# A change to a kernel

A Trainium2 kernel in raw Bass. Each change is traced through the code before it is run; then its result is given, and at the end why.

## The inputs

From the reference program:

~~~python
kernel_name = 'mk_flamingo_gated_d4_seqx_r4_61c94e'
~~~

The reference program's inputs, by name, type and shape:

~~~text
x: float32 [2, 1024, 256]
ctx_1024: float32 [2, 154, 256]
mask_BxS2_bk0: bool [2, 154]
g_xattn: float32 [4]
g_ffn: float32 [4]
L0_xattn_w_q: float32 [256, 256]
L0_xattn_w_k: float32 [256, 256]
L0_xattn_w_v: float32 [256, 256]
L0_ffn_Wr: float32 [256, 8]
L0_ffn_W1: float32 [8, 256, 1024]
L0_ffn_b1: float32 [8, 1024]
L0_ffn_W2: float32 [8, 1024, 256]
L0_ffn_b2: float32 [8, 256]
L1_xattn_ln_x_g: float32 [256]
L1_xattn_ln_x_b: float32 [256]
L1_xattn_ln_l_g: float32 [256]
L1_xattn_ln_l_b: float32 [256]
L1_xattn_q_gamma: float32 [64]
L1_xattn_k_gamma: float32 [64]
L1_xattn_W_q: float32 [256, 256]
L1_xattn_W_kv: float32 [256, 512]
L1_xattn_W_out: float32 [256, 256]
L1_xattn_b_out: float32 [256]
L1_ffn_W1: float32 [8, 256, 512]
L1_ffn_b1: float32 [8, 512]
L1_ffn_W3: float32 [8, 256, 512]
L1_ffn_b3: float32 [8, 512]
L1_ffn_W2: float32 [8, 512, 256]
L1_ffn_b2: float32 [8, 256]
L1_ffn_Wg: float32 [256, 8]
L1_ffn_bg: float32 [8]
L1_ffn_Wf: float32 [256, 256]
L1_ffn_bf: float32 [256]
L2_xattn_w_sim: float32 [768]
L2_xattn_b_sim: float32 [1]
L2_xattn_W_qv: float32 [1024, 256]
L2_xattn_b_qv: float32 [256]
L2_ffn_gate_w: float32 [8, 256]
L2_ffn_gate_b: float32 [8]
L2_ffn_rms_w: float32 [8]
L2_ffn_w1: float32 [8, 256, 512]
L2_ffn_b1: float32 [8, 512]
L2_ffn_w2: float32 [8, 512, 256]
L2_ffn_b2: float32 [8, 256]
L3_xattn_ln_g: float32 [256]
L3_xattn_ln_b: float32 [256]
L3_xattn_Wq: float32 [256, 1024]
L3_xattn_Wkv: float32 [256, 2048]
L3_xattn_Wm: float32 [256, 1024]
L3_xattn_Wo: float32 [1024, 256]
L3_xattn_bo: float32 [256]
L3_ffn_wg: float32 [32, 256]
L3_ffn_w1: float32 [32, 256, 256]
L3_ffn_w2: float32 [32, 256, 256]
L3_ffn_w3: float32 [32, 256, 256]
L3_ffn_sw1: float32 [256, 256]
L3_ffn_sw2: float32 [256, 256]
L3_ffn_sw3: float32 [256, 256]
~~~

## The kernel

This version passes the check below. Parts that the changes do not touch are left out, as marked.

~~~python
from contextlib import ExitStack, contextmanager
import concourse.bass as bass
from concourse import mybir
F32 = mybir.dt.float32
F32R = mybir.dt.float32r
I32 = mybir.dt.int32
U32 = mybir.dt.uint32
ALU = mybir.AluOpType
ACT = mybir.ActivationFunctionType
AX = mybir.AxisListType
P = 128
BATCH, SEQ, D = 2, 1024, 256
# ... lines 13 to 22 left out
    def __init__(self, engine, sem, first=0):
        self.engine, self.sem, self.first, self.n = engine, sem, first, 0
# ... lines 25 to 47 left out
def row_statistics(dve, chip, sem, first, source, twice=False):
# ... lines 49 to 55 left out
def aggregate(dve, sem, first, stats, mean, inv_std, small, twice=False):
# ... lines 57 to 96 left out
    def sb(name, shape, dtype=F32):
        return stack.enter_context(nc.sbuf_tensor(f"{stage}_{name}", shape, dtype))
# ... lines 99 to 101 left out
    def sem(name):
        semaphores.append(nc.alloc_semaphore(name=f"{stage}_{name}"))
        return semaphores[-1]
# ... lines 105 to 113 left out
        sb, _, _ = scope(nc, stack, "chip", clear=False)
# ... lines 115 to 125 left out
        self.before = sb("before", [P, P])
# ... lines 127 to 131 left out
def setup(nc, chip, I):
    with ExitStack() as stack:
        sb, psum, sem = scope(nc, stack, "setup")
# ... lines 135 to 139 left out
        def _(sp):
# ... lines 141 to 144 left out
            sp.dma_start(chip.gates[:, 0:4], I["g_xattn"].partition_broadcast(P)).then_inc(loaded, 16)
            sp.dma_start(chip.gates[:, 4:8], I["g_ffn"].partition_broadcast(P)).then_inc(loaded, 16)
# ... lines 147 to 177 left out
def l0_attention(nc, chip, I):
    with ExitStack() as stack:
        sb, psum, sem = scope(nc, stack, "l0a")
# ... lines 181 to 282 left out
        def _(dve):
# ... lines 284 to 295 left out
            def run(i, more):
# ... lines 297 to 305 left out
                for u in range(BATCH):
                    t = i + u * BATCH_TILES
                    step = Steps(dve, dve_steps, i * 6 + 3 * u)
                    step(dve.reciprocal(factor[:, u:u + 1], total[:, u:u + 1]))
# ... lines 310 to 315 left out
def spread(ap, n):
    return ap.unsqueeze(2).to_broadcast([ap.shape[0], ap.shape[1], n])
# ... lines 318 to 374 left out
def show_slots(dve, step, sem, place, slot, lane, column, lanes, columns, ids, at_column, of_token, at_lane):
# ... lines 376 to 379 left out
    step(dve.tensor_tensor(at_column, spread(column, width), columns.unsqueeze(1).to_broadcast([P, entries, width]), ALU.is_equal))
    step(dve.tensor_tensor(of_token, at_column, spread(ids, width), ALU.mult))
    for n in range(0, entries, TABLE_CHUNK):
        dve.tensor_tensor(at_lane[:, n:n + TABLE_CHUNK, :], spread(lane[:, n:n + TABLE_CHUNK], P),
                          lanes.unsqueeze(1).to_broadcast([P, TABLE_CHUNK, P]), ALU.is_equal).then_inc(sem, 1)
# ... lines 385 to 391 left out
def token_table(dve, step, sums, own, spare, table):
    step(dve.scalar_tensor_tensor(spare, sums, 0.0, own.to_broadcast([P, sums.shape[1]]), ALU.is_equal, ALU.mult))
# ... lines 394 to 419 left out
def mean_offsets(dve, step, chip, offset, p_sums):
    experts = offset.shape[2]
    step(dve.tensor_tensor(offset, spread(chip.mean[:], experts), p_sums.unsqueeze(1).to_broadcast([P, TILES, experts]), ALU.mult))
def l0_ffn(nc, chip, I):
# ... lines 424 to 431 left out
    with ExitStack() as stack:
        sb, psum, sem = scope(nc, stack, "l0f")
# ... lines 434 to 458 left out
        (loaded, b_loaded, b2_loaded, zeroed, rows_kept, constants, norm_steps, b1_turned, b1_kept, routed, exped, chose, ranked, route_steps,
         lanes_shown, inverted, tabled, placed, x_loaded, x_turned, x_kept, h_done, h_kept, y_done, y_kept, y_stored, added, y_free, passed) = (sem(n) for n in (
            "loaded", "b_loaded", "b2_loaded", "zeroed", "rows_kept", "constants", "norm_steps", "b1_turned", "b1_kept", "routed", "exped", "chose", "ranked",
            "route_steps", "lanes_shown", "inverted", "tabled", "placed", "x_loaded", "x_turned", "x_kept", "h_done", "h_kept", "y_done", "y_kept",
            "y_stored", "added", "y_free", "passed"))
# ... lines 464 to 471 left out
        def _(sp):
# ... lines 473 to 482 left out
            sp.dma_start(b2[:], I["L0_ffn_b2"].partition_broadcast(P)).then_inc(b2_loaded, 16)
# ... lines 484 to 530 left out
        def _(pe):
# ... lines 532 to 538 left out
            invert_slots(pe, p_route[:, 384:384 + SLOT_TILES], at_lane[:], of_token[:], lanes_shown).then_inc(inverted, 1)
# ... lines 540 to 549 left out
            with pe.Fori(0, E // 2) as i:
                for u in range(2):
                    pe.wait_ge(w_loaded[u], i * 32 + 32)
                    pe.sem_inc(passed, 1)
# ... lines 554 to 592 left out
        def _(dve):
# ... lines 594 to 608 left out
            step(dve.reciprocal(weight[:], weight[:]))
# ... lines 610 to 621 left out
            dve.wait_ge(inverted, 1)
# ... lines 623 to 643 left out
def l1_ffn(nc, chip, I):
# ... lines 645 to 651 left out
    with ExitStack() as stack:
        sb, psum, sem = scope(nc, stack, "l1f")
# ... lines 654 to 684 left out
        (loaded, b_loaded, b2_loaded, zeroed, rows_kept, constants, norm_steps, b_turned, b_kept, routed, exped, chose,
         ranked, route_steps, lanes_shown, inverted, placed, x_loaded, x_turned, x_kept, h_done, h3_kept, h13_kept,
         h_kept, y_done, y_kept, y_stored, all_stored, y_free, passed, mix_steps, mixed_turned, mixed_kept, out_done,
         added, biased) = (sem(n) for n in (
            "loaded", "b_loaded", "b2_loaded", "zeroed", "rows_kept", "constants", "norm_steps", "b_turned", "b_kept",
            "routed", "exped", "chose", "ranked", "route_steps", "lanes_shown", "inverted", "placed", "x_loaded",
            "x_turned", "x_kept", "h_done", "h3_kept", "h13_kept", "h_kept", "y_done", "y_kept", "y_stored",
            "all_stored", "y_free", "passed", "mix_steps", "mixed_turned", "mixed_kept", "out_done", "added", "biased"))
# ... lines 693 to 705 left out
        def _(sp):
            sp.dma_start(wg[:], I["L1_ffn_Wg"].rearrange("(c p) e -> p c e", p=P)).then_inc(loaded, 16)
            sp.dma_start(bg[:], I["L1_ffn_bg"].partition_broadcast(P)).then_inc(loaded, 16)
            for n, b in enumerate(("L1_ffn_b1", "L1_ffn_b3")):
                sp.dma_start(b13_rows[n * E * FC:(n + 1) * E * FC, :], I[b].rearrange("e (c p) -> (e c) p", p=P)).then_inc(b_loaded, 16)
            sp.dma_start(gbf[:], I["L1_ffn_bf"].partition_broadcast(P)).then_inc(b2_loaded, 16)
            sp.dma_start(b2[:], I["L1_ffn_b2"].partition_broadcast(P)).then_inc(b2_loaded, 16)
# ... lines 713 to 770 left out
        def _(pe):
# ... lines 772 to 778 left out
            invert_slots(pe, p_route[:, 384:384 + SLOT_TILES], at_lane[:], of_token[:], lanes_shown).then_inc(inverted, 1)
# ... lines 780 to 789 left out
            with pe.Fori(0, E // 2) as i:
                for u in range(2):
                    pe.wait_ge(w_loaded[u], i * 48 + 48)
                    pe.sem_inc(passed, 1)
# ... lines 794 to 861 left out
        def _(dve):
# ... lines 863 to 870 left out
            step(dve.tensor_tensor(logits[:], logits[:], bg[:].unsqueeze(1).to_broadcast([P, TILES, E]), ALU.add))
# ... lines 872 to 881 left out
            step(dve.reciprocal(total[:], total[:]))
            step(dve.tensor_tensor(weight[:], weight[:], total[:].unsqueeze(1).to_broadcast([P, K, TILES]), ALU.mult))
# ... lines 884 to 894 left out
            dve.wait_ge(inverted, 1)
            step(dve.tensor_copy(signed[:], p_route[:, 384:384 + SLOT_TILES]))
            step(dve.scalar_tensor_tensor(padding[:], signed[:], 0.0, own[:].to_broadcast([P, SLOT_TILES]), ALU.is_equal, ALU.mult))
# ... lines 898 to 913 left out
            for t in range(0, TILES, 4):
                dve.tensor_tensor(chip.x[:, t:t + 4, :], chip.x[:, t:t + 4, :], gbf[:].unsqueeze(1).to_broadcast([P, 4, D]), ALU.add
# ... lines 916 to 952 left out
def l2_attention(nc, chip, I):
    with ExitStack() as stack:
        sb, psum, sem = scope(nc, stack, "l2a")
# ... lines 956 to 983 left out
        def _(sp):
            sp.dma_start(wsim_rows[:], I["L2_xattn_w_sim"].rearrange("(c p) -> c p", p=P)).then_inc(loaded, 16)
            sp.dma_start(b_sim[:], I["L2_xattn_b_sim"].rearrange("(a d) -> a d", a=1)).then_inc(loaded, 16)
            sp.dma_start(b_qv[:], I["L2_xattn_b_qv"].partition_broadcast(P)).then_inc(loaded, 16)
# ... lines 988 to 1121 left out
        def _(pool):
            pool.wait_ge(gb_made, 1)
            for i in range(STEPS):
                pool.wait_ge(staged, 2 * i + 2)
                pool.tensor_tensor(pair(chip.x, i), pair(chip.x, i), b_qv[:].unsqueeze(1).to_broadcast([P, BATCH, D]), ALU.add
# ... lines 1127 to 1134 left out
        def _(dve):
# ... lines 1136 to 1146 left out
            def scale(i):
                dve.wait_ge(exped, 2 * i + 2)
                step = Steps(dve, scaled, 2 * i)
                step(dve.reciprocal(factor[:, i % 2, :], total[:, i % 2, :]))
# ... lines 1151 to 1200 left out
            step(dve.reciprocal(inv_sums[:], pa[:, 1, 0:BATCH]))
# ... lines 1202 to 1209 left out
def l2_ffn(nc, chip, I):
    E, F = 8, 512
    FC = F // P
    BLOCK = 512
    BLOCKS = TOKENS // BLOCK
    with ExitStack() as stack:
        sb, psum, sem = scope(nc, stack, "l2f")
# ... lines 1217 to 1224 left out
        hidden = sb("hidden", [P, FC, BLOCK])
        hidden_hi, hidden_lo = sb("hidden_hi", [P, 2, FC, BLOCK], F32R), sb("hidden_lo", [P, 2, FC, BLOCK], F32R)
# ... lines 1227 to 1232 left out
        w_hi_made, w_lo_made, x_hi_made, x_lo_made, lo_made, passed = (sem(n) for n in ("w_hi_made", "w_lo_made", "x_hi_made", "x_lo_made", "lo_made", "passed"))
# ... lines 1234 to 1245 left out
        def _(sp):
# ... lines 1247 to 1249 left out
            sp.dma_start(gate_b[:], I["L2_ffn_gate_b"].partition_broadcast(P)).then_inc(loaded, 16)
            sp.dma_start(rms_w[:], I["L2_ffn_rms_w"].partition_broadcast(P)).then_inc(loaded, 16)
# ... lines 1252 to 1258 left out
        def _(pool):
            with pool.Fori(0, E // 2) as i:
                for u in range(2):
                    pool.wait_ge(w_loaded[u], i * 32 + 32)
                    pool.wait_ge(y_done, i * (4 * BLOCKS) + (2 * (u + 1) * BLOCKS + 1))
                    pool.sem_inc(passed, 1)
                    pool.tensor_copy(w_hi[:, u, :, :], w[:, u, :, :]).then_inc(w_hi_made, 1)
        @block.tensor
        def _(pe):
# ... lines 1268 to 1281 left out
            def run(i, more):
                first = more
                def make_hidden(n):
# ... lines 1285 to 1290 left out
                    tokens = slice(b * BLOCK, (b + 1) * BLOCK)
# ... lines 1292 to 1320 left out
        def _(act):
            turn_act(act, chip, turn, p_h)
            act.wait_ge(gate_kept, 3)
            for b in range(BLOCKS):
                tokens = slice(b * BLOCK, (b + 1) * BLOCK)
# ... lines 1326 to 1344 left out
        def _(dve):
# ... lines 1346 to 1355 left out
            for b in range(BLOCKS):
                tokens = slice(b * BLOCK, (b + 1) * BLOCK)
# ... lines 1358 to 1362 left out
            step(dve.tensor_tensor(logits[:], p_s[:, 1, 0:TILES * E].rearrange("p (t e) -> p t e", e=E),
                                   gate_b[:].unsqueeze(1).to_broadcast([P, TILES, E]), ALU.add))
# ... lines 1365 to 1368 left out
            step(dve.tensor_tensor(logits[:], logits[:], rms_w[:].unsqueeze(1).to_broadcast([P, TILES, E]), ALU.mult))
# ... lines 1370 to 1373 left out
            step(dve.tensor_copy(y[:], b2_sum[:].unsqueeze(1).to_broadcast([P, TILES, D])))
# ... lines 1375 to 1400 left out
            step(dve.reciprocal(weight[:], weight[:]))
            step(dve.tensor_scalar(other[:], weight[:], 1e-6, None, ALU.add))
            step(dve.reciprocal(other[:], other[:]))
# ... lines 1404 to 1410 left out
HEAD = 64
KEYS = SEQ + CTX
KEY_CHUNKS = 10
BLOCK = 512
BLOCKS_PER_BATCH = SEQ // BLOCK
# ... lines 1416 to 1419 left out
FIRST_OUT, LAST_OUT = ("o0", "o1", "o2", "o3"), ("o4", "o5", "o6", "o7")
OWN_FIRST, OWN_LAST = ("e0", "e1", "e2", "e3"), ("e4", "e5", "e6", "e7")
def key_chunk(c):
    if c < BATCH_TILES:
        return c * P, P
    row, rows = CHUNKS[c - BATCH_TILES]
    return SEQ + row, rows
def part_columns(part):
    if part == "kc":
        return slice(SEQ, KEYS)
    return slice(int(part[1]) * BLOCK, (int(part[1]) + 1) * BLOCK)
def head_rows(h):
    return (slice(0, HEAD), slice(HEAD, P)) if h == 0 else (slice(HEAD, P), slice(0, HEAD))
def extra_rows(h):
    return slice(HEAD, HEAD + 8) if h == 0 else slice(0, 8)
def second_rows(h):
    return slice(0, HEAD + 8) if h == 0 else slice(0, P)
class Uses:
    def __init__(self, names, done, read, maxima):
        self.names, self.done, self.read, self.maxima = names, done, read, maxima
    def bank(self, name):
        return self.names.index(name) % 2
    def done_with(self, name):
        return self.done + (self.names.index(name) + 1)
    def read_before(self, name):
        return self.read + self.names.index(name) // 2
    def read_with(self, name):
        return self.read + (self.names.index(name) // 2 + 1)
class Attention:
    def __init__(self, sb, psum, sem, projected, gate, split=False, out_t=None):
        self.gate, self.split = gate, split
        self.lag = 4 if split else 2
        self.slots_together = 1 if split else 2
        self.pt_slots = 5 if split else 4
        self.exp_slots = 4
        self.prepares = 8 if split else 7
        self.q1 = sb("q1", [P, 2, 2, SEQ], F32R)
        self.q2 = sb("q2", [P, 2, 2, SEQ], F32R)
        self.k1 = sb("k1", [P, 2, 2, KEYS], F32R)
        self.k2 = sb("k2", [P, 2, 2, KEYS], F32R)
        self.v = sb("v", [P, 2, KEY_CHUNKS, 2, HEAD + 1], F32R if split else F32)
        self.pt = sb("pt", [P, 4, BLOCK])
        if split:
            self.v_lo = sb("v_lo", [P, 2, KEY_CHUNKS, 2, HEAD + 1], F32R)
            self.pt_hi, self.pt_lo = sb("pt_hi", [P, self.pt_slots, BLOCK], F32R), sb("pt_lo", [P, self.pt_slots, BLOCK], F32R)
            self.v_kept, self.lo_made = sem("v_kept"), sem("lo_made")
# ... lines 1466 to 1474 stand in the diff
        self.first_banks = (banks[:, 0:3, :], banks[:, 3:6, :])
        self.side = psum("side", [P, 2, 512])
        self.side_read = [sem("side_read0"), sem("side_read1")]
# ... lines 1478 to 1486 stand in the diff
            self.order = list(Q_PARTS + V_PARTS + FIRST_OUT + ("nA",) + LAST_OUT + ("nB",))
        else:
            self.order = list(FIRST_OUT + ("nA",) + LAST_OUT + ("nB",))
        self.prologue = Uses(self.first_order, 0, 0, 0)
    def uses_before(self, unit):
        first, each = len(self.first_order), len(self.order)
        return unit * each + first, unit * (each // 2) + first // 2
    def cycle(self, unit):
        done, read = self.uses_before(unit)
        return Uses(self.order, done, read, unit * 16 + 16)
    def last(self, unit):
        done, read = self.uses_before(unit)
        return Uses(list(FIRST_OUT + LAST_OUT + OWN_FIRST), done, read, 0)
    def epilogue(self, unit):
        done, read = self.uses_before(unit)
        return Uses(list(OWN_LAST), done + 12, read + 6, 0)
class Projection:
    def __init__(self, pe, act, dve, kept, keys_ready, w_out_ready, w_out):
        self.pe, self.act, self.dve, self.kept, self.keys_ready = pe, act, dve, kept, keys_ready
        self.w_out_ready, self.w_out = w_out_ready, w_out
class Mask:
    def __init__(self, row, ones, columns):
        self.row, self.ones, self.columns = row, ones, columns
def attention_prepare(pool, chip, a):
    ones = lambda ap: pool.memset(ap.bitcast(F32), 1.0).then_inc(a.prepared, 1)
    zeros = lambda ap: pool.memset(ap.bitcast(F32), 0.0).then_inc(a.prepared, 1)
    ones(a.k2[HEAD:HEAD + 8, :, 0, :])
    zeros(a.k2[0:HEAD, :, 1, :])
    zeros(a.q2[0:HEAD, :, 1, :])
    pool.wait_ge(a.prepared, 2)
    ones(a.k2[0:8, :, 1, :])
    ones(a.v[:, :, :, :, HEAD:HEAD + 1])
    if a.split:
        zeros(a.v_lo[:, :, :, :, HEAD:HEAD + 1])
    zeros(a.out_t[:, 1, :])
    pool.tensor_scalar(a.minus[:], chip.ident[0:8, 0:8], -1.0, None, ALU.mult).then_inc(a.prepared, 1)
def is_first(unit):
    return isinstance(unit, int) and unit == 0
def number(unit, g):
    return unit * GROUPS + (g + 1)
def side_pe(pe, chip, a, uses, name, unit, u, project):
    bank = a.side[:, uses.bank(name), :]
    if not (isinstance(unit, int) and uses is a.prologue and uses.read_before(name) == 0):
        pe.wait_ge(a.side_read[uses.bank(name)], uses.read_before(name))
    if name[0] == "n":
        h = "AB".index(name[1])
        pe.wait_ge(a.maxed, uses.maxima + 8 * (h + 1))
        ins = pe.transpose(bank[0:8, 0:P], a.maxima[:, h * 8:h * 8 + 8], chip.ident[:])
    elif name[0] == "o":
        t = int(name[1])
        if t == 0:
            pe.wait_ge(a.ot_done, number(unit, -3) + 3)
            project.w_out_ready(pe, unit, u)
        if t == 4:
            pe.wait_ge(a.ot_done, number(unit, -1) + 3)
        ins = pe.matmul(bank[:, 0:D], a.out_t[:, 1 - u, t * P:(t + 1) * P], project.w_out(unit), start=True, stop=True)
    elif name[0] == "e":
        t = int(name[1])
        if t % 4 == 0:
            pe.wait_ge(a.ot_done, number(unit, 1 if t == 0 else 3) + 3)
            project.w_out_ready(pe, unit + 1, 1 - u)
        ins = pe.matmul(bank[:, 0:D], a.out_t[:, u, t * P:(t + 1) * P], project.w_out(unit + 1), start=True, stop=True)
# ... lines 1549 to 1551 left out
def scores_pe(pe, a, unit, u, n, mask, uses, project):
# ... lines 1553 to 1562 left out
    for c in range(3):
        at, end = c * BLOCK, min((c + 1) * BLOCK, KEYS)
# ... lines 1565 to 1584 left out
def attention_pe(pe, chip, a, unit, u, uses, project, mask=None, following=True):
    slots = side_slots(bool(a.parts))
    pe.wait_ge(a.k_doubled, unit * 96 + 96)
    before = uses.read
# ... lines 1589 to 1592 left out
    def multiply_values(unit, u, n):
        b, h, c = n // 20, (n // 10) % 2, n % 10
        row, rows = key_chunk(c)
        if a.split:
# ... lines 1597 to 1599 left out
        if c == 0:
            pe.wait_ge(a.o_kept, number(unit, n // 10))
        slot = n % a.pt_slots
        parts = ((a.v, a.pt_hi), (a.v_lo, a.pt_hi), (a.v, a.pt_lo)) if a.split else ((a.v, a.pt),)
        for k, (v, pt) in enumerate(parts):
            ins = pe.matmul(a.o_bank[0:HEAD + 1, :], v[0:rows, u, c, h, :], pt[0:rows, slot, :],
                            start=c == 0 and k == 0, stop=c == KEY_CHUNKS - 1 and k == len(parts) - 1)
        ins.then_inc(a.pv_done, 1)
    def multiply_keys(n):
# ... lines 1609 to 1611 left out
        queries = slice(b * BLOCK, (b + 1) * BLOCK)
# ... lines 1613 to 1624 left out
    for at in range(0, SLOTS_OF_UNIT, a.slots_together):
# ... lines 1626 to 1630 left out
        for n in together:
            if n >= a.lag:
                multiply_values(unit, u, n - a.lag)
            elif not is_first(unit):
                multiply_values(unit - 1, 1 - u, SLOTS_OF_UNIT + n - a.lag)
    if not following:
        for n in range(SLOTS_OF_UNIT - a.lag, SLOTS_OF_UNIT):
            multiply_values(unit, u, n)
def attention_act(act, a, unit, u, uses, scale, project, mask=None, following=True):
    slots = side_slots(bool(a.parts))
    for n in range(SLOTS_OF_UNIT):
        b, h, c = n // 20, (n // 10) % 2, n % 10
        row, rows = key_chunk(c)
        act.wait_ge(a.pv_done, unit * SLOTS_OF_UNIT + (n + 1))
        act.wait_ge(a.st_done, unit * SLOTS_OF_UNIT + (n + 1))
        if n % 10 == a.lag and n > 10:
            keep_group(act, a, unit, n // 10 - 1)
        if n == a.lag and not is_first(unit):
            keep_group(act, a, unit - 1, GROUPS - 1)
        bias = mask.columns[0:rows, u * 2 + c - 8:u * 2 + c - 7] if mask is not None and c >= 8 else 0.0
        if a.split:
# ... lines 1652 to 1662 left out
def keep_group(act, a, unit, g):
    act.wait_ge(a.pv_done, unit * SLOTS_OF_UNIT + (10 * (g + 1) + a.pt_slots))
    act.wait_ge(a.ot_done, number(unit, g) + 1)
    act.copy(a.out[0:HEAD + 1, g % 2, :], a.o_bank[0:HEAD + 1, :]).then_inc(a.o_kept, 1)
def keep_part_act(act, a, uses, name, unit, u):
# ... lines 1668 to 1671 left out
    if name[0] == "v":
        j = int(name[1])
        for c in (2 * j, 2 * j + 1):
            _, rows = key_chunk(c)
            ins = act.copy(a.v[0:rows, u, c, :, 0:HEAD],
                           bank[0:rows, (c % 2) * P:(c % 2 + 1) * P].rearrange("p (h d) -> p h d", h=2))
        ins.then_inc(a.v_kept if a.split else a.side_read[uses.bank(name)], 1)
        return
    to, columns = (a.q1 if name[0] == "q" else a.k1), part_columns(name)
    for h in range(2):
        hi, _ = head_rows(h)
        act.copy(to[hi, u, h, columns], bank[hi, 0:columns.stop - columns.start]).then_inc(a.hi_kept, 1)
def keep_part_dve(dve, a, uses, name, unit, u):
    bank = a.side[:, uses.bank(name), :]
    if name[0] == "n":
        h = "AB".index(name[1])
        dve.wait_ge(a.side_done, uses.done_with(name))
        dve.tensor_tensor(a.q2[extra_rows(h), u, h, :].rearrange("p (t q) -> p t q", q=P),
                          bank[0:8, 0:P].unsqueeze(1).to_broadcast([8, 8, P]), spread(a.minus[:], P), ALU.mult
                          ).then_inc(a.side_read[uses.bank(name)], 1)
        return
    if name[0] == "v" and a.split:
        j = int(name[1])
        dve.wait_ge(a.v_kept, unit * 5 + (j + 1))
        for c in (2 * j, 2 * j + 1):
            _, rows = key_chunk(c)
            ins = dve.tensor_tensor(a.v_lo[0:rows, u, c, :, 0:HEAD],
                                    bank[0:rows, (c % 2) * P:(c % 2 + 1) * P].rearrange("p (h d) -> p h d", h=2),
                                    a.v[0:rows, u, c, :, 0:HEAD].bitcast(F32), ALU.subtract)
        ins.then_inc(a.side_read[uses.bank(name)], 1)
    if name not in Q_PARTS:
        return
    columns = part_columns(name)
    dve.wait_ge(a.hi_kept, unit * 10 + 2 * (Q_PARTS.index(name) + 1))
    for h in range(2):
        hi, other = head_rows(h)
        source = a.q1 if name[0] == "q" else a.k1
        out = a.q2[hi, u, h, columns] if name[0] == "q" else a.k1[other, u, h, columns]
        ins = dve.tensor_tensor(out, bank[hi, 0:columns.stop - columns.start], source[hi, u, h, columns].bitcast(F32), ALU.subtract)
    ins.then_inc(a.side_read[uses.bank(name)], 1)
def add_output(dve, chip, a, uses, name, u):
    t = int(name[1]) + u * BATCH_TILES
    dve.wait_ge(a.side_done, uses.done_with(name))
    dve.scalar_tensor_tensor(chip.x[:, t, :], a.side[:, uses.bank(name), 0:D], a.gate, chip.x[:, t, :],
                             ALU.mult, ALU.add).then_inc(a.side_read[uses.bank(name)], 1)
def largest(dve, a, unit, n):
    banks = a.s_bank if unit is not None else a.first_banks[n % 2]
    dve.wait_ge(a.scored, (n + 1) if unit is None else unit * 16 + (n + 1))
    dve.tensor_reduce(a.maxima[:, n:n + 1], banks.rearrange("p a b -> p (a b)")[:, 0:KEYS], AX.X, ALU.max).then_inc(a.maxed, 1)
# ... lines 1721 to 1729 stand in the diff
                if name[0] in "oe":
                    add_output(dve, chip, a, uses, name, 1 - u if name[0] == "o" else u)
                else:
                    keep_part_dve(dve, a, uses, name, unit + 1, 1 - u)
        if following:
            if project.dve is not None:
                project.dve(dve, unit + 1, 1 - u, n)
            for m in range(16):
                if score_slot(m) == n:
                    largest(dve, a, unit + 1, m)
        if a.split:
            slot, rows = n % a.pt_slots, key_chunk(n % 10)[1]
# ... lines 1742 to 1767 stand in the diff
    for g in range(GROUPS - 1):
        scale_group(pool, a, number(unit, g), g, u)
# ... lines 1770 to 1783 stand in the diff
        act.mul(a.out[0:HEAD, 1, n * P:(n + 1) * P], chip.ones[0:HEAD, :], 0.0)
        ins = act.copy(a.out[HEAD:HEAD + 1, 1, n * P:(n + 1) * P], chip.ones[HEAD:HEAD + 1, :])
    ins.then_inc(a.o_kept, 1)
# ... lines 1787 to 1793 stand in the diff
        scale_group(pool, a, k, 3, 1)
def double_parts(sp, a, unit, u):
    for j, name in enumerate(Q_PARTS):
        sp.wait_ge(a.hi_kept, unit * 10 + 2 * (j + 1))
        columns = part_columns(name)
        for h in range(2):
            hi, other = head_rows(h)
            if name[0] == "q":
                sp.dma_start(a.q1[other, u, h, columns].bitcast(F32), a.q1[hi, u, h, columns].bitcast(F32)).then_inc(a.q_doubled, 16)
            else:
                sp.dma_start(a.k2[hi, u, h, columns].bitcast(F32), a.k1[hi, u, h, columns].bitcast(F32)).then_inc(a.k_doubled, 16)
def first_maxima_pe(pe, chip, a, project, mask=None):
    for name in a.parts:
        side_pe(pe, chip, a, a.prologue, name, 0, 0, project)
    for h in range(2):
        for m in range(8):
            scores_pe(pe, a, None, 0, 8 * h + m, mask, a.prologue, project)
        side_pe(pe, chip, a, a.prologue, "n" + "AB"[h], 0, 0, project)
    pe.wait_ge(a.prepared, a.prepares)
def first_maxima_dve(dve, a):
    for h in range(2):
        for m in range(8):
            largest(dve, a, None, 8 * h + m)
        dve.wait_ge(a.prepared, a.prepares)
        keep_part_dve(dve, a, a.prologue, "n" + "AB"[h], 0, 0)
def attention_units(engine, pairs, cycle):
    units = BATCH * pairs
    cycle(0, 0, True)
    if pairs > 2:
        with engine.Fori(0, pairs - 2) as i:
            cycle(i * BATCH + 1, 1, True)
            cycle(i * BATCH + 2, 0, True)
    cycle(units - 3, 1, True)
    cycle(units - 2, 0, True)
    cycle(units - 1, 1, False)
BIAS_STEPS = TILES // 2
def add_bias_pool(pool, chip, turn, gb_made, gb):
    pool.wait_ge(gb_made, 1)
    pool.wait_ge(turn.staged, TILES)
    for t in range(0, TILES, 2):
        pool.tensor_tensor(chip.x[:, t:t + 2, :], chip.x[:, t:t + 2, :], gb.unsqueeze(1).to_broadcast([P, 2, D]), ALU.add
                           ).then_inc(gb_made, 1)
def l1_attention(nc, chip, I):
    PAIRS = 2
    INNER = 2 * HEAD * PAIRS
    HEADS = 2 * PAIRS
    CT = 2 * BATCH
    SCALE = HEAD ** -0.5
    OFF = 1e30
    with ExitStack() as kept_stack:
        sb, _, sem = scope(nc, kept_stack, "l1a")
# ... lines 1845 to 1852 left out
        with ExitStack() as stack:
# ... lines 1854 to 1878 left out
            def _(sp):
                for k, name in enumerate(("ln_x_g", "ln_x_b", "ln_l_g", "ln_l_b")):
                    sp.dma_start(rows_in[2 * k:2 * k + 2, :], I["L1_xattn_" + name].rearrange("(c p) -> c p", p=P)).then_inc(loaded, 16)
                for k, name in enumerate(("q_gamma", "k_gamma")):
                    for h in range(2):
                        sp.dma_start(rows_in[8 + k:9 + k, h * HEAD:(h + 1) * HEAD],
                                     I["L1_xattn_" + name].rearrange("(a d) -> a d", a=1)).then_inc(loaded, 16)
                sp.dma_start(mask_bytes[:], I["mask_BxS2_bk0"].rearrange("b c -> (b c)").rearrange("(a d) -> a d", a=1)).then_inc(loaded, 16)
                sp.dma_start(gb[:], I["L1_xattn_b_out"].partition_broadcast(P)).then_inc(loaded, 16)
# ... lines 1888 to 2002 left out
            def _(dve):
# ... lines 2004 to 2021 left out
                def add_squares(n):
# ... lines 2023 to 2025 left out
                    dve.tensor_reduce(sums[0:rows, n, first // HEAD:2 * HEADS],
                                      squares[0:rows, n % 2, first:2 * INNER].rearrange("p (h d) -> p h d", d=HEAD), AX.X, ALU.add
                                      ).then_inc(reduced, 1)
                def find_roots(half_of):
# ... lines 2030 to 2032 left out
                    step(dve.tensor_scalar(part(sums), part(sums), HEAD * 1e-16, None, ALU.max))
                    inverse_root(dve, step, part(inv), part(sums), 1.0 / HEAD, 0.0, (part(value), part(half)))
                def scale_tile(n):
# ... lines 2036 to 2038 left out
                    part = qk[0:rows, t, first:2 * INNER].rearrange("p (h d) -> p h d", d=HEAD)
                    dve.tensor_tensor(part, part, spread(inv[0:rows, n, first // HEAD:2 * HEADS], HEAD), ALU.mult).then_inc(scaled, 1)
# ... lines 2041 to 2049 left out
        with ExitStack() as stack:
            sb, psum, sem = scope(nc, stack, "l1a2")
            a = Attention(sb, psum, sem, projected=False, gate=chip.gates[:, 1:2],
                                  out_t=chip.xn[:, 0:8, :].rearrange("p (u t) d -> p u (t d)", u=2))
# ... lines 2054 to 2061 left out
            def keep_hi_act(act, unit, u, n):
                if 2 <= n < 7:
                    name = Q_PARTS[n - 2]
                    to = a.q1 if name[0] == "q" else a.k1
                    for h in range(2):
                        hi, _ = head_rows(h)
                        act.copy(to[hi, u, h, part_columns(name)], source_of(name, unit // 2, u)[hi]).then_inc(a.hi_kept, 1)
                if n == 7:
                    for h in range(2):
                        at = unit // 2 * P + h * HEAD
                        act.copy(a.v[:, u, 0:8, h, 0:HEAD], v_all[:, u * 8:u * 8 + 8, at:at + HEAD])
                        for c in range(2):
                            rows = CHUNKS[c][1]
                            act.copy(a.v[0:rows, u, 8 + c, h, 0:HEAD], v_all[0:rows, TILES + 2 * u + c, at:at + HEAD])
            def keep_lo_dve(dve, unit, u, n):
                if not 2 <= n < 7:
                    return
                name = Q_PARTS[n - 2]
                dve.wait_ge(a.hi_kept, unit * 10 + 2 * (n - 1))
                for h in range(2):
                    hi, other = head_rows(h)
                    columns = part_columns(name)
                    hi_values = (a.q1 if name[0] == "q" else a.k1)[hi, u, h, columns].bitcast(F32)
                    out = a.q2[hi, u, h, columns] if name[0] == "q" else a.k1[other, u, h, columns]
                    ins = dve.tensor_tensor(out, source_of(name, unit // 2, u)[hi], hi_values, ALU.subtract)
                ins.then_inc(lo_kept, 1)
            project = Projection(
                pe=None, act=keep_hi_act, dve=keep_lo_dve, kept=None,
                keys_ready=lambda pe, unit, uses: pe.wait_ge(lo_kept, unit * 5 + 5),
                w_out_ready=lambda pe, unit, u: None,
                w_out=lambda unit: wo[:, max(unit - 1, 0) // 2, :])
            uses_of = lambda unit, following: (a.cycle if following else a.last)(unit)
            @block.tensor
            def _(pe):
                pe.sem_inc(a.pv_done, a.pt_slots)
                pe.wait_ge(wo_loaded, 16)
                first_maxima_pe(pe, chip, a, project, mask)
                attention_units(pe, PAIRS, lambda unit, u, following: attention_pe(
                    pe, chip, a, unit, u, uses_of(unit, following), project, mask, following))
                last = BATCH * PAIRS - 1
                for name in OWN_LAST:
                    side_pe(pe, chip, a, a.epilogue(last), name, last, 1, project)
            @block.scalar
            def _(act):
                attention_start_act(act, chip, a)
                for n in range(8):
                    keep_hi_act(act, 0, 0, n)
                attention_units(act, PAIRS, lambda unit, u, following: attention_act(
                    act, a, unit, u, uses_of(unit, following), SCALE, project, mask, following))
            @block.vector
            def _(dve):
                for n in range(8):
                    keep_lo_dve(dve, 0, 0, n)
                first_maxima_dve(dve, a)
                attention_units(dve, PAIRS, lambda unit, u, following: attention_dve(
                    dve, chip, a, unit, u, uses_of(unit, following), project, following))
                attention_end(None, dve, None, a, BATCH * PAIRS - 1)
                for name in OWN_LAST:
                    add_output(dve, chip, a, a.epilogue(BATCH * PAIRS - 1), name, 1)
            @block.gpsimd
# ... lines 2122 to 2128 stand in the diff
            @block.sync
            def _(sp):
                double_parts(sp, a, 0, 0)
                attention_units(sp, PAIRS, lambda unit, u, following: attention_sync(sp, a, unit, u, following))
                attention_end(sp, None, None, a, BATCH * PAIRS - 1)
def l3_attention(nc, chip, I):
    PAIRS = 8
    INNER = 2 * HEAD * PAIRS
    SCALE = HEAD ** -0.5
    with ExitStack() as stack:
        sb, psum, sem = scope(nc, stack, "l3a")
        w = sb("w", [P, 4, DC, P])
        wo = sb("wo", [P, D])
        ln_rows, ln = sb("ln_rows", [2 * DC, P]), sb("ln", [P, 2 * DC])
        gb = sb("gb", [P, D])
        a = Attention(sb, psum, sem, projected=True, gate=chip.gates[:, 3:4], split=True)
        turn = TurnSemaphores(sem, "t")
        loaded, norm_steps, gb_made, ln_turned, ln_kept, w_loaded, wo_loaded = (sem(n) for n in (
            "loaded", "norm_steps", "gb_made", "ln_turned", "ln_kept", "w_loaded", "wo_loaded"))
        block = stack.enter_context(nc.Block())
        def load_weights(sp, pair):
            for k, (name, at) in enumerate((("L3_xattn_Wq", 0), ("L3_xattn_Wkv", 0), ("L3_xattn_Wkv", INNER), ("L3_xattn_Wm", 0))):
                sp.dma_start(w[:, k, :, :], I[name].rearrange("(c p) n -> p c n", p=P)[:, :, bass.ds(pair * P + at, P)]).then_inc(w_loaded, 16)
        def load_w_out(sp, pair):
            sp.dma_start(wo[:], I["L3_xattn_Wo"][bass.ds(pair * P, P), :]).then_inc(wo_loaded, 16)
        def project_pe(pe, bank, name, unit, u):
            if name == "q0" and u == 0:
                first = isinstance(unit, int) and unit == 0
                pe.wait_ge(w_loaded, 64 if first else unit * 32 + 96)
            base = u * SEQ
            if name[0] == "v":
                for chunk in (2 * int(name[1]), 2 * int(name[1]) + 1):
                    at, rows = key_chunk(chunk)
                    out = bank[0:rows, (chunk % 2) * P:(chunk % 2 + 1) * P]
                    for c in range(DC):
                        tokens = chip.xt[:, c, base + at:base + at + rows] if at < SEQ else \
                            chip.ctxt[:, c, u * CTX + at - SEQ:u * CTX + at - SEQ + rows]
                        ins = pe.matmul(out, tokens, w[:, 2 if at < SEQ else 3, c, :], start=c == 0, stop=c == DC - 1)
                return ins
            k = {"q": 0, "k": 1}[name[0]]
            if name == "kc":
                out, source, at, k = bank[:, 0:CTX], chip.ctxt, u * CTX, 3
            else:
                out, source, at = bank[:, 0:BLOCK], chip.xt, base + int(name[1]) * BLOCK
            for c in range(DC):
                ins = pe.matmul(out, w[:, k, c, :], source[:, c, at:at + out.shape[1]], start=c == 0, stop=c == DC - 1)
            return ins
# ... lines 2176 to 2183 left out
        def _(sp):
            sp.dma_start(ln_rows[0:DC, :], I["L3_xattn_ln_g"].rearrange("(c p) -> c p", p=P)).then_inc(loaded, 16)
            sp.dma_start(ln_rows[DC:2 * DC, :], I["L3_xattn_ln_b"].rearrange("(c p) -> c p", p=P)).then_inc(loaded, 16)
            sp.dma_start(gb[:], I["L3_xattn_bo"].partition_broadcast(P)).then_inc(loaded, 16)
# ... lines 2188 to 2208 left out
            cycle(BATCH * PAIRS - 1, 1, False, None)
            attention_end(sp, None, None, a, BATCH * PAIRS - 1)
        @block.tensor
        def _(pe):
            pe.sem_inc(a.pv_done, a.pt_slots)
            pe.wait_ge(loaded, 48)
            pe.transpose(a.side[:, 0, 0:2 * DC], ln_rows[:], chip.ident[0:2 * DC, 0:2 * DC]).then_inc(ln_turned, 1)
            turn_pe(pe, chip, turn, a.banks)
            pe.wait_ge(turn.turned_read, TILES)
            pe.wait_ge(wo_loaded, 16)
            first_maxima_pe(pe, chip, a, project)
            attention_units(pe, PAIRS, lambda unit, u, following: attention_pe(
                pe, chip, a, unit, u, (a.cycle if following else a.last)(unit), project, following=following))
            last = BATCH * PAIRS - 1
            for name in OWN_LAST:
                side_pe(pe, chip, a, a.epilogue(last), name, last, 1, project)
        @block.scalar
        def _(act):
            attention_start_act(act, chip, a)
            act.wait_ge(ln_turned, 1)
            act.copy(ln[:], a.side[:, 0, 0:2 * DC]).then_inc(ln_kept, 1)
            act.wait_ge(ln_kept, 1)
            turn_act(act, chip, turn, a.banks, scale=ln[:, 0:DC], bias=ln[:, DC:2 * DC])
            for name in a.parts:
                keep_part_act(act, a, a.prologue, name, 0, 0)
            attention_units(act, PAIRS, lambda unit, u, following: attention_act(
                act, a, unit, u, (a.cycle if following else a.last)(unit), SCALE, project, following=following))
        @block.vector
        def _(dve):
            row_statistics(dve, chip, norm_steps, 0, chip.x, twice=True)
            normalize_dve(dve, chip, turn, chip.x)
            dve.wait_ge(loaded, 48)
            dve.tensor_scalar(gb[:], gb[:], a.gate, None, ALU.mult).then_inc(gb_made, 1)
            dve.sem_inc(a.lo_made, a.exp_slots)
            for name in a.parts:
                keep_part_dve(dve, a, a.prologue, name, 0, 0)
            first_maxima_dve(dve, a)
            dve.wait_ge(gb_made, 1 + BIAS_STEPS)
            attention_units(dve, PAIRS, lambda unit, u, following: attention_dve(
                dve, chip, a, unit, u, (a.cycle if following else a.last)(unit), project, following=following))
            attention_end(None, dve, None, a, BATCH * PAIRS - 1)
            for name in OWN_LAST:
                add_output(dve, chip, a, a.epilogue(BATCH * PAIRS - 1), name, 1)
        @block.gpsimd
        def _(pool):
            attention_prepare(pool, chip, a)
# ... lines 2255 to 2261 stand in the diff
def l3_ffn(nc, chip, I, out):
    E, F, K = 32, 256, 4
    G, KEPT_GROUPS = 8, 4
    FC = F // P
    CAP = TOKENS * K * 5 // (E * 4)
    PIECES = ((0, P), (P, P), (2 * P, CAP - 2 * P))
    PIECE_COLUMNS, WHOLE = len(PIECES), 2
    REST = PIECES[WHOLE][1]
    PAIRS, AT_ONCE = E // 2, 4
    TABLE = E * PIECE_COLUMNS
    ENTRIES = TILES * K
    COLUMN_CHUNK = 16
    FAR = 65536.0
    TAKEN, NEVER = -4.0, -9.0
    TOKEN_AT, WEIGHTS_AT, ROW = D, D + 4, D + 4 + E
    rows = nc.dram_tensor("l3f_rows", [TOKENS + PIECE_COLUMNS * P, ROW], F32, kind="Internal").ap()
    sums = nc.dram_tensor("l3f_sums", [TOKENS + PIECE_COLUMNS * P, D], F32, kind="Internal").ap()
    with ExitStack() as stack:
        sb, psum, sem = scope(nc, stack, "l3f")
        wg_rows, wg = sb("wg_rows", [E, D]), sb("wg", [P, DC, E])
        sw1, sw3, sw2 = sb("sw1", [P, DC, F]), sb("sw3", [P, DC, F]), sb("sw2", [P, FC, D])
        w1, w3, w2 = sb("w1", [P, 2, DC, F]), sb("w3", [P, 2, DC, F]), sb("w2", [P, 2, FC, D])
        empty = sb("empty", [P, PIECE_COLUMNS, ROW])
        x_ext = sb("x_ext", [P, TILES, ROW])
        probs = sb("probs", [P, TILES, E])
        scores, chosen = sb("scores", [P, TILES, E]), sb("chosen", [P, TILES, E])
        open_scores, left_scores = sb("open_scores", [P, TILES, E + K]), sb("left_scores", [P, TILES, E + K])
        groups, left_groups = sb("groups", [P, TILES, G + K]), sb("left_groups", [P, TILES, G + K])
        largest_groups, largest_scores, places = (sb(n, [P, TILES, 8]) for n in ("largest_groups", "largest_scores", "places"))
        closed = sb("closed", [P, TILES, G])
        restart, bases, rank, upto = (sb(n, [P, E, TILES]) for n in ("restart", "bases", "rank", "upto"))
        best, total = sb("best", [P, TILES]), sb("total", [P, TILES])
        slot, lane, column_of = (sb(n, [P, TILES, K], I32) for n in ("slot", "lane", "column_of"))
        lanes, columns, ids, own = sb("lanes", [P, P], I32), sb("columns", [P, TABLE], I32), sb("ids", [P, TILES]), sb("own", [P, TABLE])
        of_token = sb("of_token", [P, ENTRIES, TABLE], F32R)
        at_lane = sb("at_lane", [P, ENTRIES, P], F32R)
        spare, table = sb("spare", [P, TABLE]), sb("table", [P, TABLE + 2 * PIECE_COLUMNS], I32)
        in_index, rest_index = sb("in_index", [P, 2, WHOLE], I32), sb("rest_index", [P, PAIRS], I32)
        rest_weight, rest_tile = sb("rest_weight", [REST, 2, PAIRS]), sb("rest_tile", [P, D])
        token_index, row_weight = sb("token_index", [P, 2, PIECE_COLUMNS], I32), sb("row_weight", [P, 2, WHOLE])
        z_silu, z_hidden = (chip.xn[:, n:n + 4, :].rearrange("p (f a) d -> p f (a d)", f=FC) for n in (0, 4))
        x_rows, xt = sb("x_rows", [P, 2, WHOLE, ROW]), sb("xt", [P, 2, DC, CAP])
        silu, hidden, y_rows = sb("silu", [P, FC, CAP]), sb("hidden", [P, FC, CAP]), sb("y_rows", [P, 2, 3, D])
        rest_flat = at_lane[:].bitcast(F32).rearrange("p n l -> p (n l)")[:, 0:PAIRS * ROW]
        rest_rows = rest_flat.rearrange("p (i r) -> p i r", r=ROW)
        p_xt, p_h, p_y = psum("p_xt", [P, DC, 512]), psum("p_h", [P, 4, 512]), psum("p_y", [P, 2, 512])
        turn = TurnSemaphores(sem, "t")
        (loaded, s_loaded, zeroed, constants, norm_steps, wg_turned, wg_kept, routed, exped, chose, ranked,
         route_steps, rows_kept, columns_shown, tokens_shown, lanes_shown, inverted, tabled, indexed, z_done,
         z_silu_kept, z_kept, z_out, z_added, x_turned, xt_kept, h_done, silu_kept, h_kept, y_done, y_kept, y_free,
         summed, based, copied, meta_kept, weighed, probs_kept, taken) = (sem(n) for n in (
            "loaded", "s_loaded", "zeroed", "constants", "norm_steps", "wg_turned", "wg_kept", "routed", "exped",
            "chose", "ranked", "route_steps", "rows_kept", "columns_shown", "tokens_shown", "lanes_shown", "inverted",
# ... lines 2315 to 2320 left out
        rest_indexed, rest_ready, rest_kept, passed = sem("rest_indexed"), sem("rest_ready"), sem("rest_kept"), sem("passed")
# ... lines 2322 to 2423 left out
        def _(pe):
# ... lines 2425 to 2477 left out
            ins.then_inc(inverted, 1)
# ... lines 2479 to 2481 left out
            def turn_rows(e, u, i):
                pe.wait_ge(x_loaded[u], i * (16 * WHOLE) + 16 * WHOLE)
                pe.wait_ge(rest_kept, i + 1)
                pe.sem_inc(passed, 1)
# ... lines 2486 to 2518 left out
        def _(act):
# ... lines 2520 to 2539 left out
            def run(e, u, i, more):
# ... lines 2541 to 2544 left out
                if more and u == 0:
                    act.wait_ge(x_turned, e + 2)
                    act.wait_ge(rest_ready, i + 2)
                    act.sem_inc(passed, 1)
# ... lines 2549 to 2558 left out
        def _(dve):
# ... lines 2560 to 2572 left out
            step(dve.reciprocal(total[:], total[:]))
# ... lines 2574 to 2599 left out
            step(dve.tensor_tensor(open_scores[:, :, 0:E].rearrange("p t (g n) -> p t g n", g=G), scores[:].rearrange("p t (g n) -> p t g n", g=G),
                                   closed[:].unsqueeze(3).to_broadcast([P, TILES, G, E // G]), ALU.subtract))
# ... lines 2602 to 2607 left out
            step(dve.reciprocal(total[:], total[:]))
# ... lines 2609 to 2626 left out
            for n in range(0, ENTRIES, COLUMN_CHUNK):
                dve.tensor_tensor(of_token[:, n:n + COLUMN_CHUNK, :], spread(flat_column[:, n:n + COLUMN_CHUNK], TABLE),
                                  columns[:].unsqueeze(1).to_broadcast([P, COLUMN_CHUNK, TABLE]), ALU.is_equal).then_inc(columns_shown, 1)
                for m in range(n, n + COLUMN_CHUNK, TABLE_CHUNK):
                    dve.tensor_tensor(at_lane[:, m:m + TABLE_CHUNK, :], spread(flat_lane[:, m:m + TABLE_CHUNK], P),
                                      lanes[:].unsqueeze(1).to_broadcast([P, TABLE_CHUNK, P]), ALU.is_equal).then_inc(lanes_shown, 1)
            shared_add(1)
            shared_mult(2)
            dve.wait_ge(inverted, 1)
# ... lines 2636 to 2653 left out
            def run(e, u, i, more):
# ... lines 2655 to 2665 left out
                dve.sem_inc(passed, 1)
# ... lines 2667 to 2696 left out
    arrays, I = {}, {}
# ... lines 2698 to 2700 left out
        I[name] = nc.dram_tensor(f"in_{name}", a.shape, mybir.dt.from_np(a.dtype), kind="ExternalInput").ap()
# ... lines 2702 to 2705 left out
~~~

## The check

Each version is built for the chip and then run in the instruction-level simulator with its race detector on. The run must end, and the outputs must be finite and agree with the reference within bounds. A version can fail by a data race, a semaphore race, a deadlock, NaN or inf, wrong values, a read of memory that it has not written, or a refusal by the build. The simulator fills memory that was never written with NaN and refuses most reads of bytes that still belong to an earlier tile.

## Change 1, to the kernel above

~~~diff
--- before.py
+++ after.py
@@ -1466,9 +1466,7 @@
         self.maxima = sb("maxima", [P, 16])
         self.minus = sb("minus", [8, 8])
         self.out = sb("out", [P, 2, BLOCK])
-        self.totals = sb("totals", [P, BLOCK // P])
-        self.inverse = sb("inverse", [1, BLOCK])
-        self.shared = sb("shared", [P, BLOCK])
+        self.shared = sb("shared", [HEAD, 2, BLOCK])
         self.out_t = sb("out_t", [P, 2, SEQ]) if out_t is None else out_t
         self.banks = banks = psum("banks", [P, 6, 512])
         self.s_bank, self.st_bank, self.o_bank = banks[:, 0:3, :], banks[:, 3:5, :], banks[:, 5, :]
@@ -1478,9 +1476,9 @@
         self.prepared, self.side_done, self.hi_kept = sem("prepared"), sem("side_done"), sem("hi_kept")
         self.q_doubled, self.k_doubled = sem("q_doubled"), sem("k_doubled")
         self.scored, self.maxed, self.st_done, self.exped = sem("scored"), sem("maxed"), sem("st_done"), sem("exped")
-        self.pv_done, self.o_kept, self.moved = sem("pv_done"), sem("o_kept"), sem("moved")
-        self.inverted, self.returned, self.row_returned = sem("inverted"), sem("returned"), sem("row_returned")
-        self.spread_done, self.ot_done, self.passed = sem("spread_done"), sem("ot_done"), sem("passed")
+        self.pv_done, self.o_kept = sem("pv_done"), sem("o_kept")
+        self.inverted, self.ot_done, self.passed = sem("inverted"), sem("ot_done"), sem("passed")
+        self.spread_out = [sem("spread_out0"), sem("spread_out1")]
         self.parts = Q_PARTS + V_PARTS if projected else ()
         self.first_order = list(self.parts + ("nA", "nB"))
         if projected:
@@ -1721,9 +1719,9 @@
 def attention_dve(dve, chip, a, unit, u, uses, project, following=True):
     slots = side_slots(bool(a.parts))
     for n in range(SLOTS_OF_UNIT):
-        if n == 12:
+        if n == a.lag + 1:
             invert_group(dve, a, number(unit, -1), 3)
-        if n > 10 and n % 10 == (7 if a.split else 6):
+        if n > 10 and n % 10 == a.lag + 1:
             invert_group(dve, a, number(unit, n // 10 - 1), n // 10 - 1)
         for name, slot in slots.items():
             if slot == n and name in uses.names:
@@ -1742,26 +1740,19 @@
             dve.wait_ge(a.exped, unit * SLOTS_OF_UNIT + (n + 1 + 2))
             dve.tensor_tensor(a.pt_lo[0:rows, slot, :], a.pt[0:rows, n % 4, :], a.pt_hi[0:rows, slot, :].bitcast(F32),
                               ALU.subtract).then_inc(a.lo_made, 1)
-def move_totals(sp, a, k, g):
-    sp.wait_ge(a.o_kept, k + 1)
-    sp.dma_start(a.totals[:], a.out[HEAD:HEAD + 1, g % 2, :]).then_inc(a.moved, 16)
+def spread_inverse(sp, a, k, g):
     sp.wait_ge(a.inverted, k + 1)
-    sp.wait_ge(a.spread_done, k + 1)
-    sp.dma_start(a.inverse[:], a.totals[:]).then_inc(a.returned, 16)
-    sp.wait_ge(a.returned, k * 16 + 16)
-    sp.sem_inc(a.row_returned, 1)
+    sp.dma_start(a.shared[:, g % 2, :], a.out[HEAD:HEAD + 1, g % 2, :].unsqueeze(1).to_broadcast([1, HEAD, BLOCK])).then_inc(a.spread_out[g % 2], 16)
 def invert_group(dve, a, k, g):
-    dve.wait_ge(a.moved, k * 16 + 16)
-    dve.reciprocal(a.totals[:], a.totals[:]).then_inc(a.inverted, 1)
+    dve.wait_ge(a.o_kept, k + 1)
+    totals = a.out[HEAD:HEAD + 1, g % 2, :]
+    dve.reciprocal(totals, totals).then_inc(a.inverted, 1)
 def scale_group(pool, a, k, g, parity):
     pool.wait_ge(a.ot_done, k + 2)
-    pool.wait_ge(a.returned, k * 16 + 16)
     pool.sem_inc(a.passed, 1)
-    pool.partition_broadcast(a.shared[0:HEAD, :], a.inverse[:], channels=HEAD).then_inc(a.spread_done, 1)
-    pool.wait_ge(a.spread_done, k + 2)
-    pool.sem_inc(a.passed, 1)
+    pool.wait_ge(a.spread_out[g % 2], k * 8 + (8 + 8 * (g % 2)))
     b, (hi, _) = g // 2, head_rows(g % 2)
-    pool.tensor_tensor(a.out_t[hi, parity, b * BLOCK:(b + 1) * BLOCK], a.out[0:HEAD, g % 2, :], a.shared[0:HEAD, :],
+    pool.tensor_tensor(a.out_t[hi, parity, b * BLOCK:(b + 1) * BLOCK], a.out[0:HEAD, g % 2, :], a.shared[:, g % 2, :],
                        ALU.mult).then_inc(a.ot_done, 1)
 def attention_pool(pool, a, unit, u):
     scale_group(pool, a, number(unit, -1), 3, 1 - u)
@@ -1770,14 +1761,14 @@
 def attention_sync(sp, a, unit, u, following=True, extra=None):
     if following:
         double_parts(sp, a, unit + 1, 1 - u)
-    move_totals(sp, a, number(unit, -1), 3)
-    move_totals(sp, a, number(unit, 0), 0)
+    spread_inverse(sp, a, number(unit, -1), 3)
+    spread_inverse(sp, a, number(unit, 0), 0)
     if extra is not None:
         extra("v4")
-    move_totals(sp, a, number(unit, 1), 1)
+    spread_inverse(sp, a, number(unit, 1), 1)
     if extra is not None:
         extra("o7")
-    move_totals(sp, a, number(unit, 2), 2)
+    spread_inverse(sp, a, number(unit, 2), 2)
 def attention_start_act(act, chip, a):
     act.sem_inc(a.exped, 2)
     for n in range(BLOCK // P):
@@ -1787,7 +1778,7 @@
 def attention_end(sp, dve, pool, a, last):
     k = number(last, 3)
     if sp is not None:
-        move_totals(sp, a, k, 3)
+        spread_inverse(sp, a, k, 3)
     if dve is not None:
         invert_group(dve, a, k, 3)
     if pool is not None:
@@ -2122,7 +2113,6 @@
             def _(pool):
                 attention_prepare(pool, chip, a)
                 pool.wait_ge(a.prepared, a.prepares)
-                pool.sem_inc(a.spread_done, 1)
                 pool.sem_inc(a.ot_done, 2)
                 attention_units(pool, PAIRS, lambda unit, u, following: attention_pool(pool, a, unit, u))
                 attention_end(None, None, pool, a, BATCH * PAIRS - 1)
@@ -2255,7 +2245,6 @@
             add_bias_pool(pool, chip, turn, gb_made, gb[:])
             pool.wait_ge(gb_made, 1 + BIAS_STEPS)
             pool.wait_ge(a.prepared, a.prepares)
-            pool.sem_inc(a.spread_done, 1)
             pool.sem_inc(a.ot_done, 2)
             attention_units(pool, PAIRS, lambda unit, u, following: attention_pool(pool, a, unit, u))
             attention_end(None, None, pool, a, BATCH * PAIRS - 1)
~~~

### Trace

1. Hunks in order.
 - Buffers: `totals` [P,4] and `inverse` [1,512] go; `shared` becomes `[HEAD, 2, BLOCK]`.
 - Semaphores: `moved`, `returned`, `row_returned` and `spread_done` go; `spread_out0` and `spread_out1` arrive.
 - `attention_dve`: inversions move from n=12 and n%10==6 or 7 to `a.lag + 1`.
 - `move_totals` becomes `spread_inverse`, one broadcasting DMA. `invert_group` works in place on row 64 of `a.out`. `scale_group` waits on `spread_out[g % 2]` and reads `a.shared[:, g % 2, :]`.
 - `attention_sync` and `attention_end` call the new helper in the same places.
 - Both pool blocks lose `sem_inc(a.spread_done, 1)`.

2. Space per partition. Before: totals 16 B, inverse 2048 B, shared 2048 B, 4112 in all. After: 2·512·4 = 4096 B. It shrinks, and the semaphore count falls by two.

3. Removed names. Each wait on `moved`, `returned` or `spread_done` in printed code sat in a replaced helper. `row_returned` and the `spread_done` seed went along with them. No printed line still names any of them.

4. Does the `spread_out` arithmetic match its increments? `number(unit, g)` is 4·unit+g+1.
 - Unit 0: k=0 with g=3 (slot 1), k=1 with g=0 (slot 0), k=2 with g=1 (slot 1), k=3 with g=2 (slot 0). Then k=4 with g=3 (slot 1).
 - Slot 1 has even k. After k=0 it holds 16, after k=2 32, after k=4 48. The wait `k * 8 + 16` gives 16, 32, 48.
 - Slot 0 has odd k: 16 after k=1, 32 after k=3. The wait `k * 8 + 8` gives 16, 32.
 - Middle trip, unit 7 of layer 3: k=28, slot 1, wait 240; its fifteenth DMA brings 240. Last k there is number(15,3)=64: wait 528, and 33 DMAs bring 528.
 Every value equals the full total through that DMA.

5. Could two DMAs share one semaphore in flight, so that partial counts of 16 satisfy a wait early? The Trainium skill's page on DMA warns of this. DMA k+2 needs `inverted` k+3, hence `o_kept` k+3, hence `keep_group` for k+2. That one waits `a.ot_done, number(unit, g) + 1` = k+3. `ot_done` starts at 2 and scale j brings it to j+3, so k+3 means scale k completed, and scale k had already waited for DMA k. One DMA per semaphore is in flight at most.

6. The same chain settles overwriting `shared`: DMA k+2 writes slot g%2 only after scale k read it. For `a.out`, ACT's rewrite of the slot by keep k+2 follows scale k, hence also the DMA's read of row 64 and DVE's in-place write. Nothing touches a slot while another engine owns it.

7. First group. `attention_start_act` fills `a.out[0:HEAD, 1, ...]` with zeros and row 64 with ones, then increments `o_kept` to 1 on its last copy; ACT is strict FIFO. `invert_group` for k=0 waits `o_kept` >= 1, reciprocal gives 1, and the DMA spreads ones. All 64 rows of slot 1 are written before pool reads them. Slot 0 is first written at k=1, after `keep_group` of group 0.

8. Are operands legal? The reciprocal reads and writes one SBUF row starting at partition 64, float32, identical addresses.
 The DMA source is `[1,512]`, unsqueezed and broadcast to [1,64,512]: partition dimension 1, then step 0 count 64, then 512 contiguous. The destination is [64,512], also 32768 elements. The repeated side is the source, which the Trainium skill's DMA page permits; no later dimension steps a partition. The earlier `totals` DMA already paired [128,4] with [1,512], so differing shapes with equal element count can build. No cast, so issue from SP is fine.
 Pool's multiply has both inputs at partition 0 and all operands in SBUF, as before.

9. Is `a.out[0:HEAD]` ordered before pool's read? ACT copy → `o_kept` → DVE → `inverted` → SP → DMA completion → pool. Each link is an increment on the producing instruction followed by a wait. The wait `a.ot_done, k + 2` also remains, with `sem_inc(a.passed, 1)` between the two waits.

10. Deadlock from earlier inversions? Layer 1, lag 2: DVE at n=3 waits for ACT's `keep_group(act, a, unit - 1, GROUPS - 1)` at n=2. ACT there needs `st_done` for n=2 and all 40 value products of the previous unit. PE issues values 38 and 39 in group at=0, and key product 2 in group at=2.
 Could PE need DVE iteration 3 to get there? Any score in slots up to 3 would reuse `s_bank` after an earlier maximum, and a side product would reuse a bank after a read at an earlier slot. DVE would have done those in iterations up to 2, since the inversion stands at the head of iteration 3. The slot tables and PE's exact order are in lines left out.

11. Later groups: DVE n=13, 23, 33 take g=0, 1, 2, and ACT keeps at n=12, 22, 32. Keep of group 0 needs value 9, issued at PE slot 11. Layer 3, lag 4: DVE n=5, 15, 25, 35 against ACT n=4, 14, 24, 34. Value 9 is at PE slot 13 and needs `lo_made` from DVE iteration 9. DVE always waits for the immediately preceding ACT iteration, with its own duties for it done.

12. Does SP close a cycle? It runs `double_parts(unit + 1)`, then spreads k=4u and 4u+1. ACT at n=2 or 4 needs scale 4u-2, at 12 or 14 scale 4u-1; SP spread both in the previous unit. ACT at 22 or 24 needs scale 4u, after `double_parts`. Layer 1 keeps its hi parts at ACT n=2..6, well before. Layer 3's slots are not printed, but this ACT wait is unchanged, and DVE no longer waits directly for a DMA from SP before an inversion. The `extra("v4")` position still precedes only spreads 4u+2 and 4u+3, needed from the next unit or by `e0`.

13. `out_t` overwrite: scale k follows keep k, which follows that group's `pv_done`. PE issued the earlier `o` reads of that parity one unit before, and matmuls complete in order. An earlier inversion cannot get ahead of this.

14. Ends: for the last unit `attention_end` supplies spread, inversion and scaling with the same k; pool's wait covers the last DMA. ACT's last keep is in a left-out, unchanged line. Numerically, the same reciprocal reaches all 64 rows, so values stay the same.

15. Weighing: no race, count error or illegal operand emerged. The riskiest access is the broadcast DMA's write to `a.shared[:, g % 2, :]`, closed by `act.wait_ge(a.ot_done, number(unit, g) + 1)`. Residual risk lies in the unprinted slot tables against the tighter DVE position. The forecast is a pass.

Verdict before the run: it passes the check (chance of passing: 88 in 100).

### Result

The version passed the check. It also gave the right result on a Trainium2 chip.

## Why change 1 passed

A near version failed with a semaphore race:

~~~text
SemaphoreRace: SP (I-4881) increments semaphore 115:l1a2_spread_out from 16 to 32 and is not ordered after Pool (I-4781)'s wait for it >= 16, which can be met by SP (I-4879) (incremented it to 16) and also by this update: on hardware the wait may pass after either.
~~~

From that version to this one:

~~~diff
--- before.py
+++ after.py
@@ -1478,5 +1478,6 @@
         self.scored, self.maxed, self.st_done, self.exped = sem("scored"), sem("maxed"), sem("st_done"), sem("exped")
         self.pv_done, self.o_kept = sem("pv_done"), sem("o_kept")
-        self.inverted, self.spread_out, self.ot_done, self.passed = sem("inverted"), sem("spread_out"), sem("ot_done"), sem("passed")
+        self.inverted, self.ot_done, self.passed = sem("inverted"), sem("ot_done"), sem("passed")
+        self.spread_out = [sem("spread_out0"), sem("spread_out1")]
         self.parts = Q_PARTS + V_PARTS if projected else ()
         self.first_order = list(self.parts + ("nA", "nB"))
@@ -1742,5 +1743,5 @@
 def spread_inverse(sp, a, k, g):
     sp.wait_ge(a.inverted, k + 1)
-    sp.dma_start(a.shared[:, g % 2, :], a.out[HEAD:HEAD + 1, g % 2, :].unsqueeze(1).to_broadcast([1, HEAD, BLOCK])).then_inc(a.spread_out, 16)
+    sp.dma_start(a.shared[:, g % 2, :], a.out[HEAD:HEAD + 1, g % 2, :].unsqueeze(1).to_broadcast([1, HEAD, BLOCK])).then_inc(a.spread_out[g % 2], 16)
 def invert_group(dve, a, k, g):
     dve.wait_ge(a.o_kept, k + 1)
@@ -1750,5 +1751,5 @@
     pool.wait_ge(a.ot_done, k + 2)
     pool.sem_inc(a.passed, 1)
-    pool.wait_ge(a.spread_out, k * 16 + 16)
+    pool.wait_ge(a.spread_out[g % 2], k * 8 + (8 + 8 * (g % 2)))
     b, (hi, _) = g // 2, head_rows(g % 2)
     pool.tensor_tensor(a.out_t[hi, parity, b * BLOCK:(b + 1) * BLOCK], a.out[0:HEAD, g % 2, :], a.shared[:, g % 2, :],
~~~

The riskiest part is consecutive spreads in flight together. SP issues DMA k once `inverted` reaches k+1. The keep behind that inversion waits `a.ot_done, number(unit, g) + 1`, which proves only scale k-2 complete, so DMA k+1 can overlap DMA k and its wait.

With one `spread_out`, Pool's wait for 16 (k=0, since `k * 16 + 16` is 16 only there) could be met by SP I-4879 or by the update from SP I-4881, which is what the message reports for Pool I-4781. The Trainium skill's DMA page describes the same hazard: engines of a later DMA can fill the count before the earlier one has landed.

The code decides the pass: `then_inc(a.spread_out[g % 2], 16)` puts neighbours on different semaphores. The next DMA on the same one is k+2. It needs keep k+2, which waits for `ot_done` at k+3. `ot_done` is seeded with 2 and scale j brings it to j+3, so scale k has already waited for DMA k and read its slot. That same order protects both slots of `a.shared` and of `a.out`.

The wait `k * 8 + (8 + 8 * (g % 2))` gives 16, 32, 48 for k=0, 2, 4 and 16, 32 for k=1, 3, each the full total through that DMA.

The trace in hindsight. The forecast was right. Step 5 decided it, with step 4's totals: 240 at k=28 (fifteenth DMA) and 528 at k=64 (thirty-third) both recount correctly. Steps 10 and 11 relied in part on PE order and slot tables in left-out lines, and step 14 on a left-out last keep. The simulator pass settles the open deadlock question for the earlier inversions in this program, and the separate chip run gave the right result. The trace did not spell out that DMA k and k+1 may overlap, which is why two semaphores are needed, though its per-slot argument covers it.

To carry over. When a DMA hand-off over alternating slots is given completion semaphores, check which earlier consumer each new DMA is ordered after. If only the one two back is guaranteed, and the new DMA is not ordered after the previous DMA's completion either, a wait for one DMA's own count on a shared semaphore can be met by the next DMA too: give each slot its own semaphore, with wait values counted per slot, or order the new DMA after the previous one's completion.
